# Rescheduling the per-batch routing and residual work on Scalar and Vector, with the output-weight split moved earlier in the prologue

A Trainium2 kernel in raw Bass, reviewed for correctness before it was run.

## The reference

~~~python
import numpy as np
import jax
import jax.numpy as jnp
def _softmax(x, axis=-1):
    return jax.nn.softmax(x, axis=axis)
def _gelu(x):
    return jax.nn.gelu(x, approximate=True)
def _silu(x):
    return jax.nn.silu(x)
def _sigmoid(x):
    return jax.nn.sigmoid(x)
def _layernorm(x, axis=-1, eps=1e-05):
    m = jnp.mean(x, axis=axis, keepdims=True)
    v = jnp.var(x, axis=axis, keepdims=True)
    return (x - m) / jnp.sqrt(v + eps)
def _scatter_add(tgt, idx, src, axis=0):
    return tgt.at[idx].add(src)
def _segment_sum(src, seg, n):
    return jax.ops.segment_sum(src, seg, n)
kernel_name = 'mk_seq_preln_d1_jaxref_r8_fcc31f'
def setup_inputs(seed: int=0):
    np.random.seed(seed)
    _w = jnp.asarray
    def _L0_attn_setup():
        import jax, jax.numpy as jnp
        import numpy as np
        B, T, C = (64, 32, 128)
        N_HEAD, HEAD_SIZE, KV_RANK = (16, 64, 128)
        BLOCK_SIZE = 32
        key = jax.random.key(seed)
        ks = jax.random.split(key, 5)
        HD = N_HEAD * HEAD_SIZE
        def init(k, shape):
            fan_in = shape[0]
            bound = 1.0 / np.sqrt(fan_in)
            return jax.random.uniform(k, shape, jnp.float32, -bound, bound)
        return {'x': jax.random.normal(ks[0], (B, T, C), jnp.float32), 'w_kv_down': init(ks[1], (C, KV_RANK)), 'w_kv_up': init(ks[2], (KV_RANK, 2 * HD)), 'w_q': init(ks[3], (C, HD)), 'w_out': init(ks[4], (HD, C))}
    _L0_attn_in = _L0_attn_setup()
    def _L0_ffn_setup():
        import jax, jax.numpy as jnp
        import numpy as np
        D_MODEL = 128
        HIDDEN = 512
        NUM_EXPERTS = 8
        TOP_K = 2
        DEPTH = 12
        DEPTH_SCALE = 1.0 / np.sqrt(DEPTH)
        key = jax.random.key(seed)
        k_x, k_r, k_g, k_u, k_d = jax.random.split(key, 5)
        s_in = 1.0 / np.sqrt(D_MODEL)
        s_hid = 1.0 / np.sqrt(HIDDEN)
        return {'x': jax.random.normal(k_x, (2, 256, D_MODEL), dtype=jnp.float32), 'Wr': jax.random.normal(k_r, (D_MODEL, NUM_EXPERTS), dtype=jnp.float32) * s_in, 'Wg': jax.random.normal(k_g, (NUM_EXPERTS, D_MODEL, HIDDEN), dtype=jnp.float32) * s_in, 'Wu': jax.random.normal(k_u, (NUM_EXPERTS, D_MODEL, HIDDEN), dtype=jnp.float32) * s_in, 'Wd': jax.random.normal(k_d, (NUM_EXPERTS, HIDDEN, D_MODEL), dtype=jnp.float32) * s_hid}
    _L0_ffn_in = _L0_ffn_setup()
    _d = {'L0_attn_x': _L0_attn_in['x'], 'L0_attn_w_kv_down': _L0_attn_in['w_kv_down'], 'L0_attn_w_kv_up': _L0_attn_in['w_kv_up'], 'L0_attn_w_q': _L0_attn_in['w_q'], 'L0_attn_w_out': _L0_attn_in['w_out'], 'L0_ffn_Wr': _L0_ffn_in['Wr'], 'L0_ffn_Wg': _L0_ffn_in['Wg'], 'L0_ffn_Wu': _L0_ffn_in['Wu'], 'L0_ffn_Wd': _L0_ffn_in['Wd']}
    _x0 = _d['L0_attn_x']
    _d['L0_attn_x'] = jax.random.normal(jax.random.fold_in(jax.random.key(seed), 1), (8, 512, 128), dtype=_x0.dtype)
    del _x0
    return _d
def reference(L0_attn_x, L0_attn_w_kv_down, L0_attn_w_kv_up, L0_attn_w_q, L0_attn_w_out, L0_ffn_Wr, L0_ffn_Wg, L0_ffn_Wu, L0_ffn_Wd):
    def _L0_attn_ref(x, w_kv_down, w_kv_up, w_q, w_out):
        import jax, jax.numpy as jnp
        import numpy as np
        B, T, C = (64, 32, 128)
        N_HEAD, HEAD_SIZE, KV_RANK = (16, 64, 128)
        BLOCK_SIZE = 32
        Bx, Tx, Cx = x.shape
        HD = N_HEAD * HEAD_SIZE
        latent_kv = x @ w_kv_down
        kv = latent_kv @ w_kv_up
        k, v = (kv[..., :HD], kv[..., HD:])
        k = k.reshape(Bx, Tx, N_HEAD, HEAD_SIZE)
        v = v.reshape(Bx, Tx, N_HEAD, HEAD_SIZE)
        q = (x @ w_q).reshape(Bx, Tx, N_HEAD, HEAD_SIZE)
        scale = HEAD_SIZE ** (-0.5)
        att = jnp.einsum('bqhd,bkhd->bhqk', q, k) * scale
        causal = jnp.tril(jnp.ones((Tx, Tx), dtype=bool))
        att = jnp.where(causal, att, -jnp.inf)
        att = jax.nn.softmax(att, axis=-1)
        y = jnp.einsum('bhqk,bkhd->bqhd', att, v)
        y = y.reshape(Bx, Tx, HD)
        return y @ w_out
    def _L0_ffn_ref(x, Wr, Wg, Wu, Wd):
        import jax, jax.numpy as jnp
        import numpy as np
        D_MODEL = 128
        HIDDEN = 512
        NUM_EXPERTS = 8
        TOP_K = 2
        DEPTH = 12
        DEPTH_SCALE = 1.0 / np.sqrt(DEPTH)
        B, T, C = x.shape
        flat_x = x.reshape(-1, C)
        logits = flat_x @ Wr
        top_vals, top_idx = jax.lax.top_k(logits, TOP_K)
        rw = jax.nn.softmax(top_vals.astype(jnp.float32), axis=-1).astype(x.dtype)
        combine = jnp.sum(rw[..., None] * jax.nn.one_hot(top_idx, NUM_EXPERTS, dtype=x.dtype), axis=1)
        g = jnp.einsum('nc,ech->neh', flat_x, Wg)
        u = jnp.einsum('nc,ech->neh', flat_x, Wu)
        h = jax.nn.silu(g) * u
        eo = jnp.einsum('neh,ehc->nec', h, Wd) * DEPTH_SCALE
        out = jnp.einsum('ne,nec->nc', combine, eo)
        return out.reshape(B, T, C)
    x = L0_attn_x
    x = x + _L0_attn_ref(_layernorm(x, axis=-1), L0_attn_w_kv_down, L0_attn_w_kv_up, L0_attn_w_q, L0_attn_w_out)
    x = x + _L0_ffn_ref(_layernorm(x, axis=-1), L0_ffn_Wr, L0_ffn_Wg, L0_ffn_Wu, L0_ffn_Wd)
    return x
_drawn_inputs = setup_inputs
def setup_inputs(seed=0):
    import zlib
    import numpy as np
    out = dict(_drawn_inputs(seed))
    spreads = {}
    factors = {'L0_attn_w_q': 6.597}
    for name, (base, spread) in spreads.items():
        noise = np.random.default_rng([zlib.crc32(name.encode()), seed]).standard_normal(out[name].shape)
        drawn = base * np.exp(spread * noise) if base else spread * noise
        out[name] = jnp.asarray(drawn.astype(out[name].dtype))
    for name, factor in factors.items():
        out[name] = (out[name] * factor).astype(out[name].dtype)
    return out
~~~

## The kernel before

This version passed the check below.

Parts that the change does not touch are left out, as marked.

~~~python
from contextlib import ExitStack
import numpy as np
import concourse.bass as bass
from concourse import mybir
F32 = mybir.dt.float32
F32R = mybir.dt.float32r
BF16 = mybir.dt.bfloat16
I32 = mybir.dt.int32
U32 = mybir.dt.uint32
ALU = mybir.AluOpType
ACT = mybir.ActivationFunctionType
AX = mybir.AxisListType
P = 128
B, T, C = 8, 512, 128
NT = T // P
NH, HD = 16, 64
NP = NH // 2
R = 128
NTOK = B * T
TILES = NTOK // P
RING = 4
E, HID, K = 8, 512, 2
HC = HID // P
STEPS = B * NP
REGION = NTOK
XB = 4
FILLS = NP
ORDER = [1, 0, 2, 3]
POS = {i: k for k, i in enumerate(ORDER)}
ROW = C + 2
PAIR = 2 * P
SLOTS = (NTOK * K + E * (P - 1)) // P
COUNTED = B - 2
WIDE = 17
BROAD = 2 * WIDE
ALL = WIDE + SLOTS - BROAD
SPOTS = 2 * RING
assert COUNTED * T * K - E * (PAIR - 1) > (WIDE - 1) * PAIR
SCALE = HD ** -0.5
DEPTH_SCALE = 12 ** -0.5
EPS = 1e-5
MASKED = -1e30
BIG = 3e38
RANK_COL = 64
TOTAL_COL = RANK_COL + NT * E
FAR = 2 * NTOK
def seen(eng, sem, count):
    if not isinstance(count, int) or count > 0:
        eng.wait_ge(sem, count)
def first_slot(t):
# ... lines 51 to 57 left out
def layer(nc, x, w_down, w_up, w_q, w_out, Wr, Wg, Wu, Wd, out):
    ctx = ExitStack()
    with ctx:
        def sb(name, shape, dt=F32):
            return ctx.enter_context(nc.sbuf_tensor(name, shape, dt))
        def sem(name):
            return ctx.enter_context(nc.semaphore(name))
        rows_dram = nc.dram_tensor("routed_rows", [E * REGION + P, ROW], F32).ap()
        X = sb("X", [P, TILES, C])
        XT = sb("XT", [P, 2, NTOK], F32R)
        Wb = sb("Wb", [P, E, 1024], F32R)
        Wo_sb = sb("Wo_sb", [P, 2, NP, C], F32R)
        W_ffn = sb("W_ffn", [P, E, 2 * HID])
        W_dn = sb("W_dn", [P, E, HC, C])
        prob = sb("prob", [P, 2 * 1280])
        PT = sb("PT", [P, 2, NT, NT, P])
# ... lines 74 to 113 left out
        picked = sb("picked", [P, K, NT, E])
        row_f = sb("row_f", [P, K, NT])
        row_i = sb("row_i", [P, K, NT], I32)
        count = sb("count", [1, E])
        count_i = sb("count_i", [1, E], I32)
# ... lines 119 to 131 left out
        y_parts = [y_sb[:, :].rearrange("p (a n) -> p a n", a=2), xT_sb[:, 0, :, :]]
        Wo_in = routed[:, :, :, :].rearrange("p k t r -> p (k t r)")[:, 0:NP * C].rearrange("p (g c) -> p g c", g=NP)
        outT = xn2T
        up_hi = Wb[:, :, :]
# ... lines 136 to 153 left out
        low_ps = ctx.enter_context(nc.psum_tensor("low_ps", [P, 2 * T], F32))
        mid_ps = ctx.enter_context(nc.psum_tensor("mid_ps", [P, 2 * T], F32))
        top_ps = ctx.enter_context(nc.psum_tensor("top_ps", [P, 2 * T], F32))
        out_ps = ctx.enter_context(nc.psum_tensor("out_ps", [P, T], F32))
        post_ps = ctx.enter_context(nc.psum_tensor("post_ps", [P, T], F32))
# ... lines 159 to 164 left out
        ROUTING = 21
        SCATTERS = {7: (0, 2), 8: (2, 4), 1: (4, 6), 4: (6, 8)}
        SPLIT_HI = {STEPS - 22: [1], STEPS - 14: [5], STEPS - 3: [0], STEPS - 2: [4, 2], STEPS - 1: [6]}
        SPLIT_LO = {STEPS - 20: [1], STEPS - 12: [5], STEPS - 2: [0]}
        PLAIN, DIRECT = 2, 4
        SPLIT_ORDER = [1, 5, 0, 4, 2, 6, 3, 7]
# ... lines 171 to 188 left out
        H = T // 2
# ... lines 190 to 194 left out
        w_in = {n: sem("w_in_" + n) for n in ("down", "q_first", "k_first", "q0", "q1", "k0", "k1", "v0", "v1")}
        wo_in = sem("wo_in")
        consts = sem("consts")
        S = {n: sem(n) for n in (
# ... lines 199 to 202 left out
            "t0_ready", "t1_ready", "t2_ready", "t3_ready", "t0_copied", "t1_copied", "t2_copied", "t3_copied",
            "y_ready", "y_copied", "y_lo_done", "wo_hi", "wo_lo", "outT_copied", "outT_ready", "out_ready",
            "x2_done", "stats2", "rstd2", "xn2_done", "xn2T_ready", "xn2T_copied", "rows_copied",
            "logits_ready", "routing", "chosen_done", "gap_done", "gap_exp_done", "ranks_ready", "rows_done", "rows_written", "rows_late", "dest_done", "base_set",
# ... lines 207 to 211 left out
        def _(sp):
# ... lines 213 to 227 left out
            load_x(1)
            sp.dma_start(Wo_in, w_out.rearrange("(g d) c -> d g c", d=P)).then_inc(wo_in, 16)
            for b in range(2, B):
                load_x(b)
# ... lines 232 to 267 left out
        def _(pool):
# ... lines 269 to 332 left out
            def post_scatter(b, first, end):
# ... lines 334 to 338 left out
                for k, t in [(k, t) for k in range(K) for t in range(NT)][first:end]:
                    nc.gpsimd.indirect_dma_start(
                        out=rows_dram, out_offset=bass.IndirectOffsetOnAxis(ap=row_i[:, k, t:t + 1], axis=0),
                        in_=routed[:, k, t, :], in_offset=None).then_inc(S["rows_written"] if b < COUNTED else S["rows_late"], 16)
            def post_gap(b):
# ... lines 344 to 352 left out
            def fill(k):
                n = E * REGION // P // 8 // FILLS
                nc.gpsimd.dma_start(
                    rows_dram[0:E * REGION, :].rearrange("(k p a r) c -> k p a (r c)", k=FILLS, p=P, a=n)[k, :, :, :],
                    W_dn[:, :, :, :].rearrange("p e h c -> p (e h c)")[:, 0:8 * ROW].unsqueeze(1).to_broadcast([P, n, 8 * ROW])
                    ).then_inc(S["rows_written"], 16)
            def step(n, k, pre=None, post=None, fills=False):
                for i in ORDER:
                    norm(n, i)
                if pre is not None and k == 2:
                    pre_rstd(pre)
                    pre_norm(pre)
                if post is not None and k == 3:
                    post_rstd(post)
                    post_xn2(post)
                if fills and k != 2:
                    fill(k - (k > 2))
                if post is not None and k in SCATTERS:
                    scatter_at(post, k)
            pool.wait_ge(S["zero_tile"], 1)
            for k in range(NP + 1):
                step(k, k, pre=1, fills=True)
            fill_last()
            for m in range(1, B - 1):
                for k in range(1, NP + 1):
                    step(NP * m + k, k, pre=m + 1, post=m - 1)
            for k in range(1, NP):
                step(NP * (B - 1) + k, k, post=B - 2)
# ... lines 381 to 411 left out
        def _(act):
            act.dma_start(w_up_sb[:, 0:P], w_up[:, 0:P]).then_inc(w_in["k_first"], 16)
            act.dma_start(w_q_sb[:, 0:P], w_q[:, 0:P]).then_inc(w_in["q_first"], 16)
            act.wait_ge(S["wdT_ready"], 1)
            nc.scalar.activation(wdT[:, :], post_ps[:, 0:P], ACT.Copy).then_inc(S["wdT_copied"], 1)
            def w_hi(W, half, ps=None):
                if ps is None:
                    act.wait_ge(w_in[f"q{half}"], 16)
                    ps = w_q_sb[:, half * T:(half + 1) * T]
                nc.scalar.activation(W[0][:, half * T:(half + 1) * T], ps, ACT.Copy).then_inc(S["whi_done"], 1)
            def pre_hi(b):
                seen(act, S["xT_ready"], b + 1)
                nc.scalar.activation(XT[:, 0, b * T:(b + 1) * T], post_ps[:, :], ACT.Copy).then_inc(S["xThi_done"], 1)
            def first_weights_hi():
                act.wait_ge(S["kv_first"], 1)
                nc.scalar.activation(Wk[0][:, 0:P], post_ps[:, 0:P], ACT.Copy).then_inc(S["whi_first"], 1)
                act.wait_ge(w_in["q_first"], 16)
                nc.scalar.activation(Wq[0][:, 0:P], w_q_sb[:, 0:P], ACT.Copy).then_inc(S["whi_first"], 1)
            def rest_k_hi():
                act.wait_ge(S["kv_ready"], 1)
                nc.scalar.activation(Wk[0][:, P:T], top_ps[:, P:T], ACT.Copy).then_inc(S["whi_done"], 1)
            def rest_q_hi():
                act.wait_ge(w_in["q0"], 16)
                nc.scalar.activation(Wq[0][:, P:T], w_q_sb[:, P:T], ACT.Copy).then_inc(S["whi_done"], 1)
            def first_pre_hi():
                act.wait_ge(S["xT_ready_first"], 1)
                nc.scalar.activation(XT[:, 0, 0:H], first_xT(0), ACT.Copy).then_inc(S["xThi_first"], 1)
                act.wait_ge(S["xT_ready"], 1)
                nc.scalar.activation(XT[:, 0, H:T], first_xT(1), ACT.Copy).then_inc(S["xThi_done"], 1)
            def first_qk_hi():
                for half, (ready, done) in enumerate((("qk_ready_first", "qkhi_first"), ("qk_ready", "qkhi_done"))):
                    for a in range(2):
                        act.wait_ge(S[ready], a + 1)
                        nc.scalar.activation(qk_sb[:, 0, a, half * H:(half + 1) * H], first_qk(half, a), ACT.Copy).then_inc(S[done], 1)
            first_weights_hi()
            rest_k_hi()
            first_pre_hi()
            rest_q_hi()
            def qk_hi(n):
                for a in range(2):
                    seen(act, S["qk_ready"], 2 * n + a + 1)
                    nc.scalar.activation(qk_sb[:, 0, a, :], mid_ps[:, a * T:(a + 1) * T], ACT.Copy).then_inc(S["qkhi_done"], 1)
            def y_copy(n):
                seen(act, S["y_ready"], n + 1)
                nc.scalar.activation(y_sb[:, :], y_ps, ACT.Copy).then_inc(S["y_copied"], 1)
            def exps(n, i):
                for h in range(2):
                    exp_head(n, i, h)
            def exp_head(n, i, h):
                seen(act, S["max_done"], 8 * n + 2 * POS[i] + h + 1)
                nc.scalar.activation(p_at(i, h), p_at(i, h), ACT.Exp, bias=neg_max[:, i, h:h + 1], scale=-1.0,
                                     accum_out=row_sum[:, i, h:h + 1]).then_inc(S["exp_done"], 1)
            def t3_copy(n):
                seen(act, S["t3_ready"], n + 1)
                nc.scalar.activation(pt_sb(3), pt_ps(3), ACT.Copy).then_inc(S["t3_copied"], 1)
            def v_copy(n, half, t, bank=0):
                seen(act, S["v_ready"], n + 1)
                nc.scalar.activation(v_sb[:, half, t, :], mid_ps[:, bank * T:(bank + 1) * T], ACT.Copy).then_inc(S["v_copied"], 1)
            def step(n, k, cur=True, nxt=True, pre=None, post=None, v=True):
                if cur:
                    exps(n, 1)
                    exps(n, 0)
                if cur:
                    exps(n, 2)
                    exp_head(n, 3, 0)
                y_copy(n - 1)
                if cur:
                    exp_head(n, 3, 1)
                if nxt:
                    qk_hi(n + 1)
                if pre is not None and k == 3:
                    pre_hi(pre)
                if post is not None and k == 4:
                    post_xn2T(post)
                if post is not None and k == 5:
                    post_gap(post)
                if post is not None and k == 6:
                    post_second(post)
                if post is not None and k == 7:
                    post_columns(post)
                if n == STEPS - 1:
                    plain_xT()
                for e in SPLIT_HI.get(n, []):
                    split_hi(e)
                if n == STEPS - 3:
                    plain_weights()
                if v:
                    v_copy(n + 3, (k + 3) % NP // NT, (k + 3) % NT)
                if k == NP:
                    post_out(n // NP - 1)
                if cur:
                    t3_copy(n)
            def split_hi(e):
                act.wait_ge(S["ffn_up_in"], 32 * E)
                if e in (0, 4):
                    act.wait_ge(S["v_ready"], B * NP)
                if e in (2, 3, 6, 7):
                    act.wait_ge(S["qk_ready"], 2 * STEPS)
                nc.scalar.activation(up_hi[:, e, :], W_ffn[:, e, :], ACT.Copy).then_inc(S["split_hi"], 1)
            def post_out(b):
                seen(act, S["out_ready"], NP * (b + 1))
                seen(act, S["logits_ready"], b)
                nc.scalar.activation(outT[:, :], out_ps[:, :], ACT.Copy).then_inc(S["outT_copied"], 1)
            def post_xn2T(b):
                seen(act, S["xn2T_ready"], b + 1)
                nc.scalar.activation(xn2T[:, :], post_bank(b), ACT.Copy).then_inc(S["xn2T_copied"], 1)
            def post_second(b):
                seen(act, S["xn2_done"], 4 * b + 4)
                seen(act, S["rows_written"], 16 * (K * NT * min(b, COUNTED) + FILLS + 1))
                seen(act, S["rows_late"], 16 * K * NT * (b - COUNTED))
                nc.scalar.activation(routed[:, 1, :, 0:C], routed[:, 0, :, 0:C], ACT.Copy).then_inc(S["rows_copied"], 1)
            def post_columns(b):
                seen(act, S["rows_copied"], b + 1)
                seen(act, S["dest_done"], b + 1)
                nc.scalar.activation(routed[:, :, :, C + 1], dest[:, :, :], ACT.Copy).then_inc(S["rows_done"], 1)
                seen(act, S["routing"], ROUTING * (b + 1))
                nc.scalar.activation(routed[:, :, :, C], weight[:, :, :], ACT.Copy).then_inc(S["rows_done"], 1)
            def post_gap(b):
                seen(act, S["gap_done"], b + 1)
                nc.scalar.activation(gap_exp[:, :], gap[:, :], ACT.Exp).then_inc(S["gap_exp_done"], 1)
            first_qk_hi()
            step0 = [(t % 2, t) for t in range(NT)]
            exps(0, 1)
            exps(0, 0)
            exps(0, 2)
            act.wait_ge(S["kv_ready"], 2)
            w_hi(Wv, 0, post_ps[:, :])
            exps(0, 3)
            qk_hi(1)
            act.wait_ge(S["kv_ready"], 3)
            w_hi(Wv, 1, post_ps[:, :])
            for bank, t in step0:
                v_copy(t, 0, t, bank)
            t3_copy(0)
            act.wait_ge(S["kv_ready"], 4)
            w_hi(Wk, 1, post_ps[:, :])
            act.wait_ge(wo_in, 16)
            nc.scalar.activation(Wo_sb[:, 0, :, :], Wo_in, ACT.Copy).then_inc(S["wo_hi"], 1)
            w_hi(Wq, 1)
            for k in range(1, NP + 1):
                step(k, k, pre=1)
            for m in range(1, B - 1):
                for k in range(1, NP + 1):
                    step(NP * m + k, k, pre=m + 1, post=m - 1)
            def plain_weights():
                act.wait_ge(S["table_done"], 1)
                e = nc.scalar.value_load(table[0:1, 0, 0:1], min_val=0, max_val=E - 1)
                nc.scalar.activation(w_plain, W_ffn[:, bass.ds(e, 1), :].rearrange("p e n -> p (e n)"), ACT.Copy).then_inc(S["w_plain"], 1)
            def plain_xT():
                seen(act, S["x_tile_T"], 1)
                nc.scalar.activation(xT_plain, post_ps[:, 0:PAIR], ACT.Copy).then_inc(S["x_plain"], 1)
            def unit_hi(j):
                e = nc.scalar.value_load(table[0:1, 0, bass.ds(first_slot(tile_of(j)), 1)], min_val=0, max_val=E - 1)
                seen(act, S["s_ready"], NT * STEPS)
                nc.scalar.activation(half_up[j % 2][:, 0, :, :], ffn_halves[:, bass.ds(e, 1), j % 2, :, :].rearrange("p e b n -> p (e b) n"),
                                     ACT.Copy).then_inc(S["unit_hi"], 1)
            def unit_copy(j):
                e = nc.scalar.snap(nc.scalar.value_load(table[0:1, 0, bass.ds(first_slot(tile_of(j)), 1)], min_val=0, max_val=E - 1))
                if j == DIRECT:
                    act.wait_ge(S["split_lo"], E)
                seen(act, S["g_ready"], j - 1)
                seen(act, S["u_ready"], j - 1)
                for part in range(2):
                    nc.scalar.activation(half_up[j % 2][:, part, :, :], up_halves[part][:, bass.ds(e, 1), j % 2, :, :].rearrange("p e b n -> p (e b) n"),
                                         ACT.Copy).then_inc(S["unit_copied"], 1)
            def tile_xT(t):
                n = P * len(slots_of(t))
                seen(act, S["x_tile_T"], t + 1)
                seen(act, S["u_ready"], first_slot(t - 1) if t > 2 else 0)
                nc.scalar.activation(xT_tile[t % 2][:, 0, 0:n], post_ps[:, 0:n], ACT.Copy).then_inc(S["x_hi"], 1)
            def tile_silu(j):
                seen(act, S["g_ready"], j + 1)
                seen(act, S["h_done"], j - 1)
                nc.scalar.activation(silu_sb[j % 2], g_ps[j % 2], ACT.Silu).then_inc(S["silu_done"], 1)
            def tile_hT(j):
                i = j - BROAD
                seen(act, S["hT_ready"], i + 1)
                seen(act, S["eo_ready"], i - 1)
                nc.scalar.activation(hT_sb[i % 2][:, :], out_ps[:, :], ACT.Copy).then_inc(S["hT_copied"], 1)
            def turn(j):
                t = tile_of(j)
# ... lines 593 to 620 left out
        def _(dve):
            nc.vector.memset(idle_bf[:, :], 0.0).then_inc(S["idle_set"], 1)
            dve.wait_ge(consts, 5)
            def pre_stats(b):
                dve.wait_ge(x_in[b], 16)
                for t in range(NT):
# ... lines 627 to 636 left out
            def pre_lo(b):
                seen(dve, S["xThi_done"], b + 1)
                o = slice(b * T, (b + 1) * T)
                nc.vector.tensor_tensor(XT[:, 1, o], post_ps[:, :], XT[:, 0, o].bitcast(F32), ALU.subtract).then_inc(S["xTlo_done"], 1)
            pre_stats(0)
            def w_lo(W, half, count, ps):
                dve.wait_ge(S["whi_done"], count)
# ... lines 644 to 673 left out
                seen(dve, S[f"t{i}_ready"], n)
                w = P * (i + 1)
                seen(dve, S["s_ready"], NT * n + max(POS[i], POS[2] if i == 0 else 0) + 1)
                for h in range(2):
                    nc.vector.tensor_tensor_reduce(out=p_at(i, h), in0=scores_at(i, h), in1=mask[:, T - w:T],
                                                   scale=-SCALE, scalar=BIG, op0=ALU.add, op1=ALU.min,
                                                   accum_out=neg_max[:, i, h:h + 1]).then_inc(S["max_done"], 1)
            def inv(n, i):
                seen(dve, S["exp_done"], 8 * n + 2 * POS[i] + 2)
                nc.vector.reciprocal(row_inv[:, i, :], row_sum[:, i, :]).then_inc(S["inv_done"], 1)
            def t_copy(n, i):
                seen(dve, S[f"t{i}_ready"], n + 1)
                nc.vector.tensor_copy(pt_sb(i), pt_ps(i)).then_inc(S[f"t{i}_copied"], 1)
            def y_lo(n):
                seen(dve, S["y_copied"], n + 1)
                seen(dve, S["out_ready"], n)
                nc.vector.tensor_tensor(y_parts[1], y_ps.rearrange("p (a n) -> p a n", a=2), y_parts[0].bitcast(F32),
                                        ALU.subtract).then_inc(S["y_lo_done"], 1)
            def qk_lo(n):
                for a in range(2):
                    seen(dve, S["qkhi_done"], 2 * n + a + 1)
                    nc.vector.tensor_tensor(qk_sb[:, 1, a, :], mid_ps[:, a * T:(a + 1) * T], qk_sb[:, 0, a, :].bitcast(F32),
                                            ALU.subtract).then_inc(S["qklo_done"], 1)
            def step(n, k, cur=True, nxt=True, pre=None, post=None):
                if cur:
                    maxes(n, 1)
                    maxes(n, 0)
                    maxes(n, 2)
                    inv(n, 1)
                    maxes(n, 3)
                    inv(n, 0)
                    inv(n, 2)
                for e in SPLIT_LO.get(n, []):
                    split_lo(e)
                if pre is not None and k == 1:
                    pre_stats(pre)
                if n == 2:
                    w_lo(Wq, 1, 6, w_q_sb[:, T:2 * T])
                if post is not None and k == 3:
                    post_aggr(post)
                if post is not None and k == 5:
                    post_choose(post)
                if post is not None and k == 7:
                    post_weights(post)
                if cur:
                    t_copy(n, 1)
                y_lo(n - 1)
                if cur:
                    inv(n, 3)
                if nxt:
                    qk_lo(n + 1)
                if cur:
                    t_copy(n, 2)
                    t_copy(n, 0)
                if n == 1:
                    w_lo(Wk, 1, 5, post_ps[:, :])
                if post is not None and k == 1:
                    post_x2(post)
                if post is not None and k == 2:
                    post_stats(post)
                if pre is not None and k == 3:
                    pre_lo(pre)
                if post is not None and k == 5:
                    post_chosen(post)
                if post is not None and k == 6:
                    post_rows(post)
                table_early(n)
            tabled = [0]
            def tab(ins):
                tabled[0] += 1
                ins.then_inc(S["tabling"], 1)
                dve.wait_ge(S["tabling"], tabled[0])
            def running_sum(of):
                for k, (a, b) in enumerate(((of, ends[:, 0, :]), (ends[:, 0, :], ends[:, 1, :]), (ends[:, 1, :], ends[:, 0, :]))):
                    tab(nc.vector.tensor_tensor(b[:, 4:4 + E], a[:, 4:4 + E], a[:, 4 - 2 ** k:4 + E - 2 ** k], ALU.add))
            def count_rows():
                tab(nc.vector.scalar_tensor_tensor(count[:, :], expert_id[0:1, 0, :], float(-REGION), base[0:1, :], ALU.mult, ALU.add))
            def count_tiles(to):
                tab(nc.vector.tensor_scalar(count_i[:, :], count[:, :], float(P - 1), None, ALU.add))
                tab(nc.vector.tensor_single_scalar(count_i[:, :], count_i[:, :], 7, op=ALU.arith_shift_right))
                tab(nc.vector.tensor_copy(to, count_i[:, :]))
            def count_pairs(to):
                tab(nc.vector.tensor_copy(count_i[:, :], count[:, :]))
                tab(nc.vector.tensor_single_scalar(count_i[:, :], count_i[:, :], 8, op=ALU.arith_shift_right))
                tab(nc.vector.tensor_copy(to, count_i[:, :]))
                tab(nc.vector.tensor_scalar(to, to, 2.0, None, ALU.mult))
            def pass_experts(first, end):
                shape = [1, end - first, E - 1]
                tab(nc.vector.tensor_tensor(past[:, first:end, :], slot_id[0:1, 0:end - first].unsqueeze(2).to_broadcast(shape),
                                            ends[:, 0, 4:3 + E].unsqueeze(1).to_broadcast(shape), ALU.is_ge))
                tab(nc.vector.tensor_tensor(jumps[:, first:end, :], past[:, first:end, :],
                                            jump[:, 0:E - 1].unsqueeze(1).to_broadcast(shape), ALU.mult))
            def place_slots(first, end):
                tab(nc.vector.tensor_reduce(table_f[:, 0, first:end], past[:, first:end, :], AX.X, ALU.add))
                tab(nc.vector.tensor_reduce(table_f[:, 1, first:end], jumps[:, first:end, :], AX.X, ALU.add))
                tab(nc.vector.scalar_tensor_tensor(table_f[:, 1, first:end], slot_id[0:1, 0:end - first], float(P), table_f[:, 1, first:end],
                                                   ALU.mult, ALU.add))
            def order_slots(first, end):
# ... lines 772 to 813 left out
            def split_lo(e):
                dve.wait_ge(S["split_hi"], SPLIT_ORDER.index(e) + 1)
                nc.vector.tensor_tensor(up_lo[:, e, :], W_ffn[:, e, :], up_hi[:, e, :].bitcast(F32), ALU.subtract)\
                    .then_inc(S["split_lo"], 1)
            def post_x2(b):
                seen(dve, S["outT_ready"], b + 1)
                xs = X[:, 4 * b:4 * b + 4, :].rearrange("p a c -> p (a c)")
# ... lines 821 to 833 left out
            def post_aggr(b):
                seen(dve, S["stats2"], 8 * b + 4)
                for t in range(NT):
                    nc.vector.bn_aggr(mv[:, t, :], stats[:, t, :]).then_inc(S["stats2"], 1)
            def made(b, k):
                seen(dve, S["routing"], ROUTING * b + k)
            def sig(ins):
                ins.then_inc(S["routing"], 1)
            def post_choose(b):
                seen(dve, S["logits_ready"], b + 1)
                ps = post_bank(b)
                sig(nc.vector.tensor_copy(logit[:, :, :].rearrange("p t e -> p (t e)"), ps[:, 0:NT * E]))
                for t in range(NT):
                    sig(nc.vector.max(top[:, t, :], ps[:, t * E:(t + 1) * E]))
                made(b, 5)
                nc.vector.tensor_tensor(gap[:, :], top[:, :, 1], top[:, :, 0], ALU.subtract).then_inc(S["gap_done"], 1)
                for t in range(NT):
                    sig(nc.vector.max_index(top_i[:, t, :], top[:, t, :], logit[:, t, :]))
            def post_chosen(b):
                made(b, 9)
                sig(nc.vector.tensor_copy(top_f[:, :, :], top_i[:, :, 0:K]))
                made(b, 10)
                for k in range(K):
                    sig(nc.vector.tensor_tensor(chosen[:, k, :, :], expert_id[:, :, :],
                                                top_f[:, :, k].unsqueeze(2).to_broadcast([P, NT, E]), ALU.is_equal))
                made(b, 12)
                nc.vector.tensor_tensor(chosen_bf[:, :, :], chosen[:, 0, :, :], chosen[:, 1, :, :], ALU.add)\
                    .then_inc(S["chosen_done"], 1)
            def post_rows(b):
                seen(dve, S["ranks_ready"], b + 1)
                ps = post_bank(b)
                sig(nc.vector.tensor_tensor(pos[:, :, :], ps[:, RANK_COL:RANK_COL + NT * E].rearrange("p (t e) -> p t e", e=E),
                                            base[:, :].unsqueeze(1).to_broadcast([P, NT, E]), ALU.add))
                made(b, 13)
                sig(nc.vector.tensor_tensor(base[:, :], ps[:, TOTAL_COL:TOTAL_COL + E], base[:, :], ALU.add))
                for k in range(K):
                    sig(nc.vector.tensor_tensor(picked[:, k, :, :], chosen[:, k, :, :], pos[:, :, :], ALU.mult))
                made(b, 16)
                sig(nc.vector.tensor_reduce(row_f[:, :, :], picked[:, :, :, :], AX.X, ALU.add))
            def post_weights(b):
                nc.vector.tensor_scalar(dest[:, :, :], dest[:, :, :], float(T), None, ALU.add).then_inc(S["dest_done"], 1)
                seen(dve, S["gap_exp_done"], b + 1)
                sig(nc.vector.tensor_scalar(weight[:, 1, :], gap_exp[:, :], 1.0, 1 / DEPTH_SCALE, ALU.add, ALU.mult))
                made(b, 18)
                sig(nc.vector.reciprocal(weight[:, 0, :], weight[:, 1, :]))
                sig(nc.vector.tensor_copy(row_i[:, :, :], row_f[:, :, :]))
                made(b, 19)
                sig(nc.vector.tensor_tensor(weight[:, 1, :], gap_exp[:, :], weight[:, 0, :], ALU.mult))
            first_qk_lo()
            maxes(0, 1)
            rest_q_lo()
            maxes(0, 0)
            maxes(0, 2)
            inv(0, 1)
            maxes(0, 3)
            inv(0, 0)
            inv(0, 2)
            w_lo(Wv, 0, 3, post_ps[:, :])
            t_copy(0, 1)
            inv(0, 3)
            qk_lo(1)
            w_lo(Wv, 1, 4, post_ps[:, :])
            for i in (2, 0):
                t_copy(0, i)
            dve.wait_ge(S["wo_hi"], 1)
            nc.vector.tensor_tensor(Wo_sb[:, 1, :, :], Wo_in, Wo_sb[:, 0, :, :].bitcast(F32), ALU.subtract)\
                .then_inc(S["wo_lo"], 1)
            dve.wait_ge(consts, 18)
            nc.vector.memset(tiles_of[:, :, :], 0.0).then_inc(S["base_set"], 1)
            nc.vector.memset(ends[:, :, :], 0.0).then_inc(S["base_set"], 1)
            nc.vector.memset(done[:, :, :], 0.0).then_inc(S["base_set"], 1)
            nc.vector.tensor_scalar(base[:, :], expert_id[:, 0, :], float(REGION), None, ALU.mult).then_inc(S["base_set"], 1)
            dve.wait_ge(S["base_set"], 4)
            for k in range(1, NP + 1):
                step(k, k, pre=1)
            for m in range(1, B - 1):
                for k in range(1, NP + 1):
                    step(NP * m + k, k, pre=m + 1, post=m - 1)
            def unit_lo(j):
                e = nc.vector.value_load(table[0:1, 0, bass.ds(first_slot(tile_of(j)), 1)], min_val=0, max_val=E - 1)
                seen(dve, S["unit_hi"], j - PLAIN + 1)
                nc.vector.tensor_tensor(half_up[j % 2][:, 1, :, :], ffn_halves[:, bass.ds(e, 1), j % 2, :, :].rearrange("p e b n -> p (e b) n"),
                                        half_up[j % 2][:, 0, :, :].bitcast(F32), ALU.subtract).then_inc(S["unit_lo"], 1)
            def tile_xT(t):
                n = P * len(slots_of(t))
                seen(dve, S["x_hi"], t)
                nc.vector.tensor_tensor(xT_tile[t % 2][:, 1, 0:n], post_ps[:, 0:n], xT_tile[t % 2][:, 0, 0:n].bitcast(F32), ALU.subtract)\
                    .then_inc(S["x_lo"], 1)
            def tile_meta(t):
                first, n = first_slot(t), len(slots_of(t))
                spot, q = first % SPOTS, first % RING
                seen(dve, S[f"x_tile_in{t % RING}"], landings(t))
                for j in slots_of(t):
                    seen(dve, S[f"eo_out{j % RING}"], landings(j - SPOTS))
                nc.vector.tensor_copy(meta_w[:, spot:spot + n], x_in_tile[t % RING][:, 0:n, C]).then_inc(S["meta_done"], 1)
                nc.vector.scalar_tensor_tensor(meta_row[:, spot:spot + n], x_in_tile[t % RING][:, 0:n, C + 1], float(FAR), pad_row[:, q:q + n],
                                               ALU.add, ALU.min).then_inc(S["meta_done"], 1)
            def tile_h(j):
                seen(dve, S["silu_done"], j + 1)
                seen(dve, S["u_ready"], j + 1)
                seen(dve, S["down_ready"], min(j - 1, BROAD))
                seen(dve, S["hT_ready"], j - 1 - BROAD)
# ... lines 936 to 960 left out
            def late(j):
                if j == 0:
                    split_lo(3)
                if j == 1:
                    post_x2(B - 1)
                    post_stats(B - 1)
                    post_aggr(B - 1)
# ... lines 968 to 971 left out
                if j == 6:
                    post_choose(B - 1)
                if j == 7:
                    post_chosen(B - 1)
                if j == 9:
                    post_rows(B - 1)
# ... lines 978 to 991 left out
        def _(pe):
# ... lines 993 to 1062 left out
            def values(n, pair, cur):
                if cur:
                    seen(pe, S["max_done"], 8 * (n + 1) + 2)
                for i in range(NT if not cur else 0):
                    seen(pe, S[f"t{i}_copied"], n + 1)
                half, o = pair // NT, pair % NT * P
# ... lines 1069 to 1073 left out
            def project_out(n, pair):
# ... lines 1075 to 1077 left out
                for k, (w, part) in enumerate(((0, 0), (1, 0), (0, 1))):
                    last = nc.tensor.matmul(out_ps[:, :].rearrange("p (a n) -> p a n", a=2), Wo_sb[:, w, pair, :], y_parts[part],
                                            start=(pair + k == 0), stop=(pair == NP - 1 and k == 2), skip_group_check=True)
                last.then_inc(S["out_ready"], 1)
            def post_out(b):
# ... lines 1083 to 1087 left out
                last.then_inc(S["outT_ready"], 1)
            def step(m, k, cur=True, nxt=True, pre=None, post=None, v=True):
                n = NP * m + k
                if cur:
# ... lines 1092 to 1096 left out
                if nxt:
                    project(n + 1, (k + 1) % NP, m + (k + 1) // NP)
                if post is not None:
                    if k == 4:
                        post_xn2T(post, pre)
                    if k == 6:
                        post_ranks(post)
                    if k == 1:
                        post_out(post)
                if pre is not None and k == 3:
                    pre_T(pre, m)
                project_out(n - 1, (k - 1) % NP)
                if n == STEPS - 1:
# ... lines 1110 to 1117 left out
                if cur:
                    transposes(n, 0)
                if post is not None and k == 4:
                    post_logits(post)
                if cur:
                    transposes(n, 3)
            def post_xn2T(b, pre=None):
                seen(pe, S["xn2_done"], 4 * b + 4)
                seen(pe, S["x2_done"], b + 1)
                if b == B - 2:
                    seen(pe, S["routing"], ROUTING * (b - 1) + 14)
                if pre is not None:
                    seen(pe, S["xTlo_done"], pre + 1)
                for t in range(NT):
                    last = nc.tensor.transpose(post_bank(b)[:, t * P:(t + 1) * P], routed[:, 0, t, 0:C], ident[:, :])
# ... lines 1133 to 1186 left out
            for k in range(1, NP + 1):
                step(0, k, pre=1)
            for m in range(1, B - 1):
                for k in range(1, NP + 1):
                    step(m, k, pre=m + 1, post=m - 1)
            def tile_xT(t):
                seen(pe, S[f"x_tile_in{t % RING}"], landings(t))
# ... lines 1194 to 1303 left out
_INS = {"L0_attn_x": (NTOK, C), "L0_attn_w_kv_down": None, "L0_attn_w_kv_up": None, "L0_attn_w_q": None,
        "L0_attn_w_out": None, "L0_ffn_Wr": None, "L0_ffn_Wg": None, "L0_ffn_Wu": None, "L0_ffn_Wd": None}
def kernel(**inputs):
# ... lines 1307 to 1310 left out
    for name, shape in _INS.items():
# ... lines 1312 to 1314 left out
        args.append(nc.dram_tensor(f"in_{name}", a.shape, mybir.dt.from_np(a.dtype), kind="ExternalInput").ap())
    args.append(nc.dram_tensor("out_0", (NTOK + RING * P, C), F32, kind="ExternalOutput").ap())
# ... lines 1317 to 1320 left out
~~~

## The change

The change spreads the side work of each batch more evenly over the eight attention steps, so that Vector and Scalar delay the softmax pipeline less. Residual add, input statistics, top-2 choice, one-hot choice and gap exponential each move by up to one step. The integer row-index conversion joins the rank computation, and the `routing` waits are renumbered to match. In the prologue the high/low split of the output weight starts before the value copies.

~~~diff
--- before.py
+++ after.py
@@ -482,11 +482,10 @@
                 if pre is not None and k == 3:
                     pre_hi(pre)
                 if post is not None and k == 4:
                     post_xn2T(post)
-                if post is not None and k == 5:
+                if post is not None and k == 6:
                     post_gap(post)
-                if post is not None and k == 6:
                     post_second(post)
                 if post is not None and k == 7:
                     post_columns(post)
                 if n == STEPS - 1:
@@ -539,15 +538,15 @@
             exps(0, 3)
             qk_hi(1)
             act.wait_ge(S["kv_ready"], 3)
             w_hi(Wv, 1, post_ps[:, :])
+            act.wait_ge(wo_in, 16)
+            nc.scalar.activation(Wo_sb[:, 0, :, :], Wo_in, ACT.Copy).then_inc(S["wo_hi"], 1)
             for bank, t in step0:
                 v_copy(t, 0, t, bank)
             t3_copy(0)
             act.wait_ge(S["kv_ready"], 4)
             w_hi(Wk, 1, post_ps[:, :])
-            act.wait_ge(wo_in, 16)
-            nc.scalar.activation(Wo_sb[:, 0, :, :], Wo_in, ACT.Copy).then_inc(S["wo_hi"], 1)
             w_hi(Wq, 1)
             for k in range(1, NP + 1):
                 step(k, k, pre=1)
             for m in range(1, B - 1):
@@ -704,16 +703,16 @@
                     inv(n, 0)
                     inv(n, 2)
                 for e in SPLIT_LO.get(n, []):
                     split_lo(e)
-                if pre is not None and k == 1:
-                    pre_stats(pre)
+                if post is not None and k == 2:
+                    post_x2(post)
                 if n == 2:
                     w_lo(Wq, 1, 6, w_q_sb[:, T:2 * T])
                 if post is not None and k == 3:
                     post_aggr(post)
-                if post is not None and k == 5:
-                    post_choose(post)
+                if post is not None and k == 6:
+                    post_chosen(post)
                 if post is not None and k == 7:
                     post_weights(post)
                 if cur:
                     t_copy(n, 1)
@@ -726,16 +725,16 @@
                     t_copy(n, 2)
                     t_copy(n, 0)
                 if n == 1:
                     w_lo(Wk, 1, 5, post_ps[:, :])
-                if post is not None and k == 1:
-                    post_x2(post)
+                if pre is not None and k == 1:
+                    pre_stats(pre)
                 if post is not None and k == 2:
                     post_stats(post)
                 if pre is not None and k == 3:
                     pre_lo(pre)
                 if post is not None and k == 5:
-                    post_chosen(post)
+                    post_choose(post)
                 if post is not None and k == 6:
                     post_rows(post)
                 table_early(n)
             tabled = [0]
@@ -869,16 +868,17 @@
                 for k in range(K):
                     sig(nc.vector.tensor_tensor(picked[:, k, :, :], chosen[:, k, :, :], pos[:, :, :], ALU.mult))
                 made(b, 16)
                 sig(nc.vector.tensor_reduce(row_f[:, :, :], picked[:, :, :, :], AX.X, ALU.add))
+                made(b, 17)
+                sig(nc.vector.tensor_copy(row_i[:, :, :], row_f[:, :, :]))
             def post_weights(b):
                 nc.vector.tensor_scalar(dest[:, :, :], dest[:, :, :], float(T), None, ALU.add).then_inc(S["dest_done"], 1)
                 seen(dve, S["gap_exp_done"], b + 1)
                 sig(nc.vector.tensor_scalar(weight[:, 1, :], gap_exp[:, :], 1.0, 1 / DEPTH_SCALE, ALU.add, ALU.mult))
-                made(b, 18)
+                made(b, 19)
                 sig(nc.vector.reciprocal(weight[:, 0, :], weight[:, 1, :]))
-                sig(nc.vector.tensor_copy(row_i[:, :, :], row_f[:, :, :]))
-                made(b, 19)
+                made(b, 20)
                 sig(nc.vector.tensor_tensor(weight[:, 1, :], gap_exp[:, :], weight[:, 0, :], ALU.mult))
             first_qk_lo()
             maxes(0, 1)
             rest_q_lo()
@@ -892,13 +892,13 @@
             t_copy(0, 1)
             inv(0, 3)
             qk_lo(1)
             w_lo(Wv, 1, 4, post_ps[:, :])
-            for i in (2, 0):
-                t_copy(0, i)
+            t_copy(0, 2)
             dve.wait_ge(S["wo_hi"], 1)
             nc.vector.tensor_tensor(Wo_sb[:, 1, :, :], Wo_in, Wo_sb[:, 0, :, :].bitcast(F32), ALU.subtract)\
                 .then_inc(S["wo_lo"], 1)
+            t_copy(0, 0)
             dve.wait_ge(consts, 18)
             nc.vector.memset(tiles_of[:, :, :], 0.0).then_inc(S["base_set"], 1)
             nc.vector.memset(ends[:, :, :], 0.0).then_inc(S["base_set"], 1)
             nc.vector.memset(done[:, :, :], 0.0).then_inc(S["base_set"], 1)
~~~

## The check

The check is the build for the chip, then a run in the instruction-level simulator with its race detector on. The run must end, and the outputs must be finite and agree with the reference within bounds. The ways it can end:

A. it passes
B. a data race: two accesses to the same memory (SBUF, PSUM or DRAM) that nothing orders, a PSUM bank conflict among them
C. a semaphore race: a wait that different increments can meet, or an increment or clear that is not ordered with a wait and can change what the wait sees
D. deadlock or hang: instructions wait on each other for ever, whether the build finds the cycle, the simulator stops, or the run times out
E. NaN or inf turns up in an output or on the way
F. wrong values: finite, but they differ from the reference by more than the check allows
G. a read of memory that was never written or still holds another tile's data, or an access out of bounds
H. the build refuses the kernel: no space, an operand or instruction that the hardware rules do not allow, or a check of the builder such as low-precision accumulation
I. the chip stops the program with an error

## The review, before the run

**`routing` counts.** `post_choose` gives 9 increments and `post_chosen` brings the count to 12. `post_rows` now reaches 18: pos 13, base 14, picked 16, `row_f` 17, `row_i` 18. `post_weights` gives 19, 20 and 21, so `ROUTING = 21` still holds. `made(b, 17)` covers `row_f`, `made(b, 19)` the sum and `made(b, 20)` the reciprocal. The PE wait `ROUTING * (b - 1) + 14` still names the base update. Safe.

**`post_x2` at k=2, early.** PE next uses the post bank in `pre_T` at k=3. Before that it needs the q/k low parts for step 3, which Vector writes in `qk_lo` during step 2, after `post_x2`. `post_stats` still follows. Safe.

**`pre_stats` at the end of k=1.** Pool needs it at k=2, and nothing in Vector step 1 depends on that Pool work. It still precedes `post_stats`. Safe.

**Choice and ranks.** PE `post_ranks` at k=6 needs `chosen_done`, now produced early in Vector step 6. Ahead of it stand only `maxes`, three `inv` and, at n=62, `split_lo(0)`. These need this step's scores, earlier transposes, Scalar's exps and an earlier `split_hi`. None needs PE past `post_ranks`, so there is no cycle. The reads of `post_bank(b)` in `post_choose` precede `chosen_done`, so the rank matmuls cannot collide with them.

**Gap.** `gap_done` comes late in Vector step 5. Scalar uses it at k=6, and `post_weights` waits for `gap_exp_done` at k=7. No cycle.

**Prologue.** `wo_hi` needs `wo_in` and Scalar work that already preceded `w_lo(Wv, 1, 4, ...)`, so putting `t_copy(0, 0)` behind `wo_lo` closes no loop. `values(0)` waits for `max_done` of step 1, which still follows that copy. One residual doubt is whether a staging buffer in the omitted declarations aliases `Wo_sb`, since its write now precedes `kv_ready` 4.

**`row_i`, the least trusted place.** Pool's `indirect_dma_start` takes its offsets from `row_i[:, k, t:t + 1]`. `SCATTERS` sends pieces (0,2) and (2,4) of a batch at k=7 and k=8. Rows are complete only at k=7, so (4,6) and (6,8) must go at k=1 and k=4 of the next group. When Vector handles batch b, the last two scatters of b-1 were issued at Pool step 4. They read `row_i[:, 1, 2:4]`.

Before the change, Vector rewrote `row_i` in `post_weights` at k=7, after `inv(n, 1)`, `inv(n, 0)` and `inv(n, 2)` of that step. Those wait for exps that Scalar issues after `post_second(b)` of step 6. `post_second` waits for `16 * (K * NT * min(b, COUNTED) + FILLS + 1)` on `rows_written`. So the old write was ordered after completion of every scatter of b-1.

Now the write is in `post_rows(b)`, late in k=6. By then Vector has seen exps and `qk_hi` of step 6, all issued before Scalar's `post_second`. It has also seen transposes of step 6 and `ranks_ready`. None visibly carries `rows_written`. The transposes prove through Pool's `norm` only that Pool went past issuing the scatters. The Trainium skill's DMA page says the completion semaphore is the ordering an author has. No such wait was added beside `made(b, 17)`.

This first matters for b=1, at n=22. In time the scatter is probably finished, so values should be right. The fault would be missing ordering on `row_i`. If the simulator ties the offset read to Pool's issue, the `norm` chain suffices and the version passes. In the tail the `row_i` write for batch B-1, now in `post_rows(B - 1)`, no longer follows `gap_exp_done`.

**Numerics and shapes.** The same operations run on the same operands; no dtype or index changes.

Chances: A 41%, B 47%, C 3%, D 4%, E 0.5%, F 2.5%, G 1%, H 0.5%, I 0.5%.

Forecast: B.

## The result

The version failed with a data race.

~~~text
RaceCondition: Single-core race (core 0)
WRITE(row_i) without proper synchronization with prior op READ(row_i) that updates rows_written to 256, but this WRITE only waited on rows_written >= 240.
Prior Instruction I-1219 :  PL DMACopy out=[dt.float32@routed_rows_set:[[130, 32896], [1, 130]]] in=[dt.float32@routed_set+780:[[1040, 128], [1, 130]], dt.int32@row_i_set+6:[[8, 128], [1, 1]], R[Pool_last_index_1217]] queue=qPoolDynamic mode=Copy oob_is_err=True cce_op=AluOpType.bypass single_packet=False ant_dge_precooked=False  update:S[rows_written]+=16
Current Instruction I-6935 : DVE TensorCopy wait:S[routing]>=38 out=[dt.int32@row_i_set:[[8, 128], [1, 8]]] in=[dt.float32@row_f_set:[[8, 128], [1, 8]]]  update:S[routing]++1
~~~

## The repair

A later version passed the same check. Against the failing version:

~~~diff
--- before.py
+++ after.py
@@ -864,18 +864,20 @@
                 sig(nc.vector.tensor_tensor(pos[:, :, :], ps[:, RANK_COL:RANK_COL + NT * E].rearrange("p (t e) -> p t e", e=E),
                                             base[:, :].unsqueeze(1).to_broadcast([P, NT, E]), ALU.add))
                 made(b, 13)
                 sig(nc.vector.tensor_tensor(base[:, :], ps[:, TOTAL_COL:TOTAL_COL + E], base[:, :], ALU.add))
                 for k in range(K):
                     sig(nc.vector.tensor_tensor(picked[:, k, :, :], chosen[:, k, :, :], pos[:, :, :], ALU.mult))
                 made(b, 16)
                 sig(nc.vector.tensor_reduce(row_f[:, :, :], picked[:, :, :, :], AX.X, ALU.add))
                 made(b, 17)
+                seen(dve, S["rows_written"], 16 * (K * NT * min(b, COUNTED) + FILLS + 1))
+                seen(dve, S["rows_late"], 16 * K * NT * (b - COUNTED))
                 sig(nc.vector.tensor_copy(row_i[:, :, :], row_f[:, :, :]))
             def post_weights(b):
                 nc.vector.tensor_scalar(dest[:, :, :], dest[:, :, :], float(T), None, ALU.add).then_inc(S["dest_done"], 1)
                 seen(dve, S["gap_exp_done"], b + 1)
                 sig(nc.vector.tensor_scalar(weight[:, 1, :], gap_exp[:, :], 1.0, 1 / DEPTH_SCALE, ALU.add, ALU.mult))
                 made(b, 19)
                 sig(nc.vector.reciprocal(weight[:, 0, :], weight[:, 1, :]))
                 made(b, 20)
                 sig(nc.vector.tensor_tensor(weight[:, 1, :], gap_exp[:, :], weight[:, 0, :], ALU.mult))
~~~

## Why

**The fault.** `post_rows(b)` gained `sig(nc.vector.tensor_copy(row_i[:, :, :], row_f[:, :, :]))`, with no new wait but `made(b, 17)`. That wait orders the copy after the `tensor_reduce` that makes `row_f`. It says nothing about the Pool DMAs that read `row_i` as their offsets.

**The current instruction.** The tool's `S[routing]>=38` is `ROUTING * b + k` = 21 * 1 + 17, so the write is the copy for batch 1. The Vector loop calls `post_rows` at k == 6 with `post=m - 1`, so this is m = 2, n = 22. It rewrites all eight columns of `row_i`.

**The prior instruction.** `row_i_set+6` is element 6 of the [K, NT] row, that is k = 1, t = 2. It is the seventh scatter of a batch, in the pair `(6, 8)`. Nine fills come first (`FILLS + 1`), worth 144. Seven scatters of batch 0 add 112, which gives the 256 in the message. The eighth scatter brings 272. `SCATTERS` puts `(6, 8)` at k = 4, and batch 0 has no row numbers before k = 6 of m = 1. The pair therefore goes out at k = 4 of m = 2, shortly before the rewrite.

The Vector engine was known to be behind 240 only, which is the nine fills and six scatters. The last two offset reads had no completion ordered before the write. The tool names one of them.

**Why the old place was ordered.** The copy stood in `post_weights` at k = 7, after `inv(n, 1)`, `inv(n, 0)` and `inv(n, 2)`. Those wait on `exp_done` of step 23. Scalar issues those exps after `post_second(1)` of step 22, which waits for `rows_written` at 16 * (8 + 8 + 1) = 272. The order came indirectly through Scalar. Moving the copy one step earlier put it ahead of that chain, because Vector's Scalar waits up to that point name work that precedes `post_second` in step 6.

**The repair.** The line `seen(dve, S["rows_written"], 16 * (K * NT * min(b, COUNTED) + FILLS + 1))` removes the reported race. For b = 1 it waits for 272, which covers 256 and the eighth scatter. The line `seen(dve, S["rows_late"], 16 * K * NT * (b - COUNTED))` does the same for batches whose scatters count on the other semaphore. For b = 7 it asks for 128, batch 6's eight scatters. At b = 6 its count is zero and `seen` emits nothing.

This cures the fault: the writer now waits for completion of every earlier scatter of `row_i`. For b = 0 the first line waits only for the fills, which the hazard does not need. The repaired version passed.

**Unrelated lines.** The moves of `post_x2`, `pre_stats`, `post_choose`, `post_chosen` and `post_gap`, the earlier `Wo_sb` split and the `made` numbers 19 and 20 all stay in the repaired version. Returning the copy to `post_weights` would probably serve too (not run).

**Not settled.** The body of `scatter_at` and the route by which Vector learned of 240 stand in lines left out. The message shows one pair of accesses. Whether later batches or the tail batch also raced is not shown.

## On a chip

It could do harm: a scatter that took its offset after the rewrite would send a batch-0 row to a batch-1 row number. The Trainium skill's DMA page names the completion semaphore as the ordering an author has, and its GPSIMD page says consecutive Pool instructions are no barrier between the cores. Nothing shown says when the chip reads the offsets, and the rewrite comes about two steps after the issue, so it may seldom or never strike in practice.

## The review in hindsight

The review was right, and the step that decided it was comparing the old and new positions of the `row_i` write against the chain through Scalar. It found that `post_second` at step 6 carried the `rows_written` wait to the old copy at k = 7, and that "the write is in `post_rows(b)`, late in k=6", before that chain applies. It also named the batch and step, b = 1 and n = 22, and the columns `row_i[:, 1, 2:4]`. The message bears out the batch, and with the code the step, through 38 = 21 + 17, and the first of the two columns through offset 6.

One detail was incomplete. "None visibly carries `rows_written`" holds for the lines printed, but the tool shows that Vector was already ordered behind 240, so part of the count did reach it. The missing part was the last pair of scatters.

The 41% for a pass rested on the open question whether the offset read ends at Pool's issue. The run settles it for this checker: the read stays open until the DMA's semaphore update. The old version could not settle it, since its write sat behind 272, the full count, and would pass either way.

## What to carry to other kernels

When an instruction that overwrites a buffer moves earlier, list every outstanding reader and find the wait that ordered the old position. It may be an indirect one through another engine that the new position no longer sits behind. An indirect DMA reads its offset tile as well as its data, and this checker holds that read open until the DMA's completion semaphore. Renumbering the waits for the producer's inputs does not protect the buffer from its previous readers.
